# A change to a kernel

A Trainium2 kernel in Tile. Each change is traced through the code before it is run; then its result is given, and at the end why.

## The kernel

This version passes the check below.

~~~python
from contextlib import ExitStack
import concourse.bass as bass
import concourse.tile as tile
from concourse import mybir
from concourse.masks import make_identity
from concourse._compat import with_exitstack
F32 = mybir.dt.float32
AF = mybir.ActivationFunctionType
ALU = mybir.AluOpType
PSUM = bass.MemoryType.PSUM
DRAM = bass.MemoryType.DRAM
P = 128
EPS = 1e-5
@with_exitstack
def triangle_then_gated_row_kernel(ctx: ExitStack, tc: tile.TileContext, a: dict, out: bass.AP):
    nc = tc.nc
    x = a["x"].rearrange("b i j c -> (b i) j c")
    y = out.rearrange("b i j c -> (b i) j c")
    N, _, C = x.shape
    H = a["L0_conv_Wl"].shape[1]
    assert C == P and H == P and N % P == 0
    NB = N // P
    G = 64
    NG = N // G
    XR = 8
    KEEP = 2
    RG = 4
    A = 14
    cpool = ctx.enter_context(tc.tile_pool(name="const", bufs=1))
    dpool = ctx.enter_context(tc.tile_pool(name="scratch", bufs=1, space=DRAM))
    lr_d = dpool.tile([H, N, N, 2], F32, name="lr_d")
    core_d = dpool.tile([N, H, N], F32, name="core_d")
    rstd_d = dpool.tile([N, N], F32, name="rstd_d")
    def seq(ins):
        return tc.keep_in_program_order(ins)
    def const(shape, name):
        return cpool.tile(shape, F32, tag=name, name=name)
    def load(dst, src, queue=nc.sync):
        seq(queue.dma_start(out=dst, in_=src))
    def column(name, queue=nc.sync):
        t = const([P, 1], "col_" + name)
        load(t, a[name].rearrange("(p o) -> p o", o=1), queue)
        return t
    def matrix(name):
        t = const([P, P], "mat_" + name)
        load(t, a[name])
        return t
    chunks = [(kb, ig, c) for kb in range(NB) for ig in range(NG) for c in range(G // XR)]
    kept = {(NB - 1, ig): None for ig in range(NG - KEEP, NG)}
    end2 = ctx.enter_context(ExitStack())
    with ExitStack() as ctx2:
        lrp = ctx2.enter_context(tc.tile_pool(name="lr", bufs=2))
        inp = ctx2.enter_context(tc.tile_pool(name="p2in", bufs=3))
        loaded2 = {}
        def load_h(h):
            if h < H:
                t = inp.tile([P, NB, N, 2], F32, tag="lrh", name="lrh")
                src = lr_d[h].rearrange("(b p) i s -> p b (i s)", p=P)
                i1 = 2 * G * (NG - KEEP)
                dst = t.rearrange("p b i s -> p b (i s)")
                seq(nc.sync.dma_start(out=dst[:, :NB - 1], in_=src[:, :NB - 1]))
                seq(nc.sync.dma_start(out=dst[:, NB - 1, :i1], in_=src[:, NB - 1, :i1]))
                loaded2[h] = t
        with tc.tile_pool(name="p1x", bufs=6, side="right") as xp, \
             tc.tile_pool(name="p1w", bufs=3, side="right") as wp, \
             tc.tile_pool(name="p1s", bufs=5, side="right") as sp, \
             tc.tile_pool(name="p1t", bufs=2, space=PSUM) as tps, \
             tc.tile_pool(name="p1p", bufs=3, space=PSUM) as pps:
            NQ = XR // 4
            AHEAD = NQ + 4
            HS = H // 8
            loaded, normed = {}, {}
            lr, full = {}, []
            def load_chunk(n, queue=nc.sync):
                if n < len(chunks):
                    kb, ig, c = chunks[n]
                    i0 = ig * G + c * XR
                    xt = xp.tile([P, XR, C], F32, tag="xt", name="xt")
                    seq(queue.dma_start(
                        out=xt, in_=x[i0:i0 + XR, kb * P:(kb + 1) * P, :].rearrange("i k c -> k i c")
                    ))
                    loaded[n] = xt
            for n in range(2):
                load_chunk(n)
            stage = lrp.tile([P, H, G, 2], F32, tag="lr", name="stage").rearrange("p h i s -> p (h i s)")
            wst, wcat = stage[:, 0:4 * H], stage[:, 4 * H:8 * H]
            bst, bcat = stage[0:1, 8 * H:12 * H], stage[0:1, 12 * H:16 * H]
            m1, d = stage[:, 16 * H:17 * H], stage[:, 17 * H:17 * H + 1]
            sides = ("l", "r", "lg", "rg")
            for n, w in enumerate(sides):
                load(wst[:, n * H:(n + 1) * H], a["L0_conv_W" + w], nc.scalar)
            g0, b0 = column("L0_conv_norm_g", nc.scalar), column("L0_conv_norm_b", nc.scalar)
            for n, b in enumerate(sides):
                load(bst[:, n * H:(n + 1) * H], a["L0_conv_b" + b].rearrange("(o h) -> o h", o=1), nc.scalar)
            for n in range(2, 6):
                load_chunk(n, nc.scalar)
            ident = const([P, P], "ident")
            make_identity(nc, ident)
            avg = const([P, P], "avg")
            seq(nc.vector.memset(avg, 1.0 / P))
            mhalf = const([P, 16], "mhalf")
            seq(nc.vector.memset(mhalf, -0.5))
            warm = const([P, 1], "warm")
            seq(nc.scalar.activation(warm, mhalf[:, 0:1], AF.Sigmoid))
            wz = const([P, 4 * H], "wz")
            p1 = pps.tile([P, 2, 4 * H], F32, tag="pr", name="p1")
            def fold():
                for t, st in ((wcat, wst), (bcat, bst)):
                    for g in range(2):
                        seq(nc.vector.tensor_copy(
                            t[:, g * 2 * H:(g + 1) * 2 * H].rearrange("p (h s) -> p s h", s=2),
                            st[:, g * 2 * H:(g + 1) * 2 * H].rearrange("p (s h) -> p s h", s=2),
                        ))
                seq(nc.vector.tensor_sub(d, b0, g0))
                seq(nc.vector.tensor_scalar(m1, avg, d, None, ALU.mult))
                seq(nc.tensor.matmul(p1[:, 0], lhsT=m1, rhs=wcat, start=True, stop=False))
                seq(nc.tensor.matmul(p1[:, 0], lhsT=avg[0:1, :], rhs=bcat, start=False, stop=True))
            def weights():
                seq(nc.vector.scalar_tensor_tensor(wz, wcat, g0, p1[:, 0], ALU.mult, ALU.add))
            wc = const([P, C], "wc")
            bz = const([P, 1], "bz")
            later = []
            def after(kind, name):
                shape, view = ([P, 1], "(p o) -> p o") if kind == "col" else ([P, P], None)
                t = const(shape, kind + "_" + name)
                later.append((t, a[name].rearrange(view, o=1) if view else a[name]))
                return t
            go, bo = after("col", "L0_conv_onorm_g"), after("col", "L0_conv_onorm_b")
            wout0, bout0 = after("mat", "L0_conv_Wout"), after("col", "L0_conv_bout")
            wg0, bg0 = after("mat", "L0_conv_Wg"), after("col", "L0_conv_bg")
            wleft, bleft = after("mat", "L1_conv_W_left"), after("col", "L1_conv_b_left")
            weq, beq = after("mat", "L1_conv_W_eq"), after("col", "L1_conv_b_eq")
            wright, bright = after("mat", "L1_conv_W_right"), after("col", "L1_conv_b_right")
            wgate, bgate = after("mat", "L1_conv_W_gate"), after("col", "L1_conv_b_gate")
            wout1, bout1 = after("mat", "L1_conv_W_out"), after("col", "L1_conv_b_out")
            lns, lnb = const([P, C], "lns"), const([P, C], "lnb")
            later.append((lns, a["L1_conv_ln_scale"].partition_broadcast(P)))
            later.append((lnb, a["L1_conv_ln_bias"].partition_broadcast(P)))
            def late_weights():
                ps = tps.tile([P, 4, P], F32, tag="pt", name="pw")
                m2 = wp.tile([P, 4, C], F32, tag="z", name="m2")[:, 0]
                seq(nc.vector.tensor_scalar(m2, avg, go, -1.0, ALU.mult, ALU.mult))
                seq(nc.tensor.matmul(ps[:, 0], lhsT=m2, rhs=wout0, start=True, stop=True))
                seq(nc.vector.scalar_tensor_tensor(wc, wout0, go, ps[:, 0], ALU.mult, ALU.add))
                seq(nc.tensor.matmul(ps[:, 1, 0:1], lhsT=wout0, rhs=bo, start=True, stop=True))
                seq(nc.vector.tensor_add(bz, ps[:, 1, 0:1], bout0))
                seq(nc.vector.tensor_add(wleft, wleft, weq))
                seq(nc.vector.tensor_add(bleft, bleft, beq))
                for n, (w, b) in enumerate(((wleft, bleft), (wgate, bgate), (wright, bright))):
                    p4 = ps[:, 2, n:n + 1]
                    seq(nc.tensor.matmul(p4, lhsT=w, rhs=bout1, start=True, stop=True))
                    seq(nc.vector.tensor_sub(b, b, p4))
                seq(nc.vector.tensor_scalar(bright, bright, float(N), None, ALU.mult))
                seq(nc.vector.tensor_scalar(lns, lns, -1.0, None, ALU.mult))
            def stats(n, q, half):
                if q == 0 and half == 0:
                    normed[n] = [sp.tile(s, F32, tag=t, name=t) for t, s in
                                 (("st", [P, XR, 6]), ("mv", [P, XR, 2]), ("rs", [P, XR]), ("sh", [P, XR]))]
                st, mv, rs, sh = normed[n]
                r0 = 4 * q + 2 * half
                for r in range(r0, r0 + 2):
                    seq(nc.vector.bn_stats(st[:, r, :], loaded[n][:, r, :]))
                for r in range(r0, r0 + 2):
                    seq(nc.vector.bn_aggr(mv[:, r, :], st[:, r, :]))
            def powers(n, q):
                if q == NQ - 1:
                    _, mv, rs, sh = normed[n]
                    seq(nc.gpsimd.tensor_scalar(rs, mv[:, :, 1], EPS, 1.0, ALU.add, ALU.mult))
                    seq(nc.gpsimd.tensor_tensor(rs, rs, mhalf[:, :XR], ALU.pow))
                    seq(nc.gpsimd.tensor_tensor(sh, mv[:, :, 0], rs, ALU.mult))
                    seq(nc.gpsimd.tensor_scalar(sh, sh, -1.0, 1.0, ALU.mult, ALU.add))
            def scale(n, q):
                xt, (_, _, rs, sh) = loaded[n], normed[n]
                z = wp.tile([P, 4, C], F32, tag="z", name="z")
                for r in range(4):
                    rr = 4 * q + r
                    seq(nc.gpsimd.tensor_scalar(
                        z[:, r, :], xt[:, rr, :], rs[:, rr:rr + 1], sh[:, rr:rr + 1], ALU.mult, ALU.add
                    ))
                return z
            def front(z):
                pt = tps.tile([P, 4, P], F32, tag="pt", name="pt")
                for r in range(4):
                    seq(nc.tensor.transpose(pt[:, r, :], z[:, r, :], ident))
                zt = wp.tile([P, 4, P], F32, tag="zt", name="zt")
                seq(nc.scalar.copy(zt, pt))
                return zt
            def store_slice():
                if full:
                    kb, ig, hs, t = full.pop(0)
                    seq(nc.sync.dma_start(
                        out=lr_d[hs:hs + HS, kb * P:(kb + 1) * P, ig * G:(ig + 1) * G, :].rearrange(
                            "h k i s -> k h (i s)"),
                        in_=t[:, hs:hs + HS].rearrange("k h i s -> k h (i s)"),
                    ))
            def back(n, q, zt, half):
                kb, ig, c = chunks[n]
                if c == 0 and q == 0 and half == 0:
                    lr[kb, ig] = lrp.tile([P, H, G, 2], F32, tag="lr", name="lr")
                t = lr[kb, ig]
                pr = pps.tile([P, 2, 4 * H], F32, tag="pr", name="pr")
                for r in range(2):
                    seq(nc.tensor.matmul(pr[:, r, :], lhsT=zt[:, 2 * half + r, :], rhs=wz, start=True, stop=True))
                sg = wp.tile([P, 2, 2 * H], F32, tag="sg", name="sg")
                seq(nc.scalar.activation(sg, pr[:, :, 2 * H:], AF.Sigmoid))
                i0 = c * XR + 4 * q + 2 * half
                seq(nc.vector.tensor_tensor(
                    t[:, :, i0:i0 + 2, :],
                    pr[:, :, :2 * H].rearrange("k i (h s) -> k h i s", s=2),
                    sg.rearrange("k i (h s) -> k h i s", s=2),
                    ALU.mult,
                ))
                if c == G // XR - 1 and q == NQ - 1 and half == 1:
                    if (kb, ig) in kept:
                        kept[kb, ig] = t
                    else:
                        full.extend((kb, ig, hs, t) for hs in range(0, H, HS))
            steps = [(n, q) for n in range(len(chunks)) for q in range(NQ)]
            zs = {}
            for k in range(AHEAD):
                for half in range(2):
                    stats(*steps[k], half)
                if k == 1:
                    fold()
                if k == 2:
                    weights()
                if k < AHEAD - 1:
                    powers(*steps[k])
                if k == 1:
                    zs = {j: scale(*steps[j]) for j in range(2)}
                    zt = front(zs.pop(0))
            for k, (n, q) in enumerate(steps):
                ahead = None
                if k + 2 < len(steps):
                    zs[k + 2] = scale(*steps[k + 2])
                if k + AHEAD - 1 < len(steps):
                    powers(*steps[k + AHEAD - 1])
                for half in range(2):
                    back(n, q, zt, half)
                    if half == 0 and k + 1 < len(steps):
                        ahead = front(zs.pop(k + 1))
                    if k + AHEAD < len(steps):
                        stats(*steps[k + AHEAD], half)
                zt = ahead
                if q == NQ - 1:
                    del loaded[n], normed[n]
                    load_chunk(n + 6)
                store_slice()
                if k == 4:
                    for t, src in later:
                        load(t, src)
                if k == 20:
                    late_weights()
                if k == len(steps) - 2 * G // 4 + 16:
                    assert not full
                    for h in range(3):
                        load_h(h)
        rrp, spool, rp = (end2.enter_context(tc.tile_pool(name=n, bufs=b, side="right", reuse_waits="tile"))
                     for n, b in (("p2r", 2), ("stats", 1), ("rstd", 2)))
        with tc.tile_pool(name="p2out", bufs=2, side="right", reuse_waits="tile") as op, \
             tc.tile_pool(name="p2sq", bufs=1, side="right", reuse_waits="tile") as qp, \
             tc.tile_pool(name="p2ps", bufs=2, space=PSUM, reuse_waits="tile") as ps:
            csum = spool.tile([P, NB, N], F32, name="csum")
            csq = spool.tile([P, NB, N], F32, name="csq")
            seq(nc.vector.memset(csum, 0.0))
            seq(nc.vector.memset(csq, 0.0))
            right = {}
            def fill(h):
                if h < H:
                    t = loaded2[h]
                    rr = right[h] = rrp.tile([P, NB, N], F32, tag="rr", name="rr")
                    i1 = G * (NG - KEEP)
                    seq(nc.gpsimd.tensor_copy(rr[:, :NB - 1], t[:, :NB - 1, :, 1]))
                    seq(nc.gpsimd.tensor_copy(rr[:, NB - 1, :i1], t[:, NB - 1, :i1, 1]))
                    for (kb, ig), lrt in kept.items():
                        i = slice(ig * G, (ig + 1) * G)
                        seq(nc.gpsimd.tensor_copy(t[:, kb, i, 0], lrt[:, h, :, 0]))
                        seq(nc.gpsimd.tensor_copy(rr[:, kb, i], lrt[:, h, :, 1]))
            fill(0)
            for h in range(H):
                fill(h + 1)
                t, rr = loaded2.pop(h), right.pop(h)
                pc = ps.tile([P, NB, 512], F32, tag="pc", name="pc")
                for kb in range(NB):
                    for ib in range(NB):
                        seq(nc.tensor.matmul(
                            pc[:, ib, :N], lhsT=t[:, kb, ib * P:(ib + 1) * P, 0], rhs=rr[:, kb],
                            start=(kb == 0), stop=(kb == NB - 1),
                        ))
                ct = op.tile([P, NB, N], F32, tag="ct", name="ct")
                seq(nc.scalar.copy(ct, pc[:, :, :N]))
                sq = qp.tile([P, NB, N], F32, tag="sq", name="sq")
                seq(nc.scalar.activation(sq, ct, AF.Square))
                seq(nc.vector.tensor_add(csum, csum, ct))
                seq(nc.vector.tensor_add(csq, csq, sq))
                load_h(h + 3)
                queue = nc.sync if h < H - 3 else nc.scalar
                seq(queue.dma_start(out=core_d[:, h, :].rearrange("(b p) j -> p b j", p=P), in_=ct))
    with ExitStack() as ctx3:
        def pool(name, bufs, **kw):
            return ctx3.enter_context(tc.tile_pool(name=name, bufs=bufs, reuse_waits="tile", **kw))
        xip, fp, inp, op = pool("p3x", 4), pool("p3f", A + 4), pool("p3in", 3), pool("p3out", 3)
        wp, lp, sp = pool("p3w", 4), pool("p3l", 7), pool("p3s", 4)
        ps, ps2 = pool("p3ps", 4, space=PSUM), pool("p3ps2", 4, space=PSUM)
        def bank(name):
            return ps.tile([P, 512], F32, tag="bank", name=name)
        def work(name, pool=wp):
            return pool.tile([P, N], F32, tag=name, name=name)
        cols = [slice(b * P, (b + 1) * P) for b in range(NB)]
        lnsb = lns.unsqueeze(1).to_broadcast([P, NB, C])
        lnbb = lnb.unsqueeze(1).to_broadcast([P, NB, C])
        rows, yts, pair, quad, xin, cin = {}, {}, {}, {}, {}, {}
        def load_x(i0):
            if i0 < N:
                xt = xin[i0] = xip.tile([P, RG, NB, C], F32, tag="xt", name="xt")
                seq(nc.sync.dma_start(out=xt, in_=x[i0:i0 + RG].rearrange("i (b p) c -> p i b c", p=P)))
        def load_core(i0):
            if i0 < N:
                ct = inp.tile([P, RG, N], F32, tag="ct", name="ct")
                seq(nc.sync.dma_start(out=ct, in_=core_d[i0:i0 + RG].rearrange("i h j -> h i j")))
                rt = inp.tile([P, RG, N], F32, tag="rt", name="rt")
                seq(nc.sync.dma_start(
                    out=rt.rearrange("p i j -> p (i j)"),
                    in_=rstd_d[i0:i0 + RG].rearrange("i j -> (i j)").partition_broadcast(P),
                ))
                cin[i0] = ct, rt
        def rstd():
            def temp(tag, bufs):
                return rp.tile([P, N], F32, tag=tag, name=tag, bufs=bufs)
            w = [(temp("ve", NB), temp("r", NB)) for _ in range(NB)]
            for b, (ve, r) in enumerate(w):
                m = temp("m", 2)
                seq(nc.vector.scalar_tensor_tensor(m, csum[:, b], 1.0 / (H * H), csum[:, b], ALU.mult, ALU.mult))
                seq(nc.vector.scalar_tensor_tensor(ve, csq[:, b], 1.0 / H, m, ALU.mult, ALU.subtract))
                seq(nc.vector.tensor_scalar(ve, ve, 0.0, EPS, ALU.max, ALU.add))
                seq(nc.scalar.activation(r, ve, AF.Sqrt))
            for b, (ve, r) in enumerate(w):
                m = temp("m", 2)
                seq(nc.vector.reciprocal(m, r))
                seq(nc.vector.tensor_mul(r, m, m))
                seq(nc.vector.scalar_tensor_tensor(r, r, -0.5, ve, ALU.mult, ALU.mult))
                seq(nc.vector.scalar_tensor_tensor(r, r, 1.5, m, ALU.add, ALU.mult))
                seq(nc.gpsimd.dma_start(out=rstd_d[b * P:(b + 1) * P, :], in_=r))
        D = 10
        def front(f):
            r = rows.get(f - 2)
            if r:
                pg = bank("pg")
                seq(nc.tensor.matmul(pg[:, :N], lhsT=wg0, rhs=r["xT"], start=True, stop=True))
                gT = r["gT"] = work("gT", fp)
                seq(nc.scalar.activation(gT, pg[:, :N], AF.Sigmoid, bias=bg0))
            if f < N:
                if f % RG == 0:
                    load_x(f + 4 * RG)
                pxt = bank("pxt")
                for b, s in enumerate(cols):
                    seq(nc.tensor.transpose(pxt[:, s], xin[f // RG * RG][:, f % RG, b, :], ident))
                xT = work("xT", fp)
                seq(nc.scalar.copy(xT, pxt[:, :N]))
                rows[f] = {"xT": xT}
        def right_sums(m):
            q = quad[m]
            pq = bank("pq")
            seq(nc.tensor.matmul(pq[:, :4], lhsT=wright, rhs=q["tot"], start=True, stop=True))
            q["rsum"] = sp.tile([P, 4], F32, tag="rsum", name="rsum")
            seq(nc.vector.tensor_scalar(q["rsum"], pq[:, :4], bright, None, ALU.add))
        def scale_core(i):
            ct, rt = cin[i // RG * RG]
            cs = rows[i]["cs"] = work("cs")
            seq(nc.gpsimd.tensor_tensor(cs, ct[:, i % RG], rt[:, i % RG], ALU.mult))
        def layer0(i):
            r = rows[i]
            m, n = divmod(i, 4)
            if n == 0:
                quad[m] = {"tot": sp.tile([P, 4], F32, tag="tot", name="tot")}
            pr = bank("pr")
            seq(nc.tensor.matmul(pr[:, :N], lhsT=wc, rhs=r["cs"], start=True, stop=True))
            seq(nc.vector.scalar_tensor_tensor(pr[:, :N], pr[:, :N], bz, r["gT"], ALU.add, ALU.mult))
            x1T = r["x1T"] = work("x1T", lp)
            seq(nc.vector.scalar_tensor_tensor(
                x1T, pr[:, :N], bout1, r["xT"], ALU.add, ALU.add, accum_out=quad[m]["tot"][:, n:n + 1]
            ))
        def out_matrix(i):
            wo = rows[i]["wo"] = wp.tile([P, C], F32, tag="wo", name="wo")
            m, n = divmod(i, 4)
            seq(nc.scalar.activation(wo, wout1, AF.Copy, scale=quad[m]["rsum"][:, n:n + 1]))
        def gated_left(i):
            r = rows[i]
            pg2, pl = bank("pg2"), bank("pl")
            seq(nc.tensor.matmul(pg2[:, :N], lhsT=wgate, rhs=r["x1T"], start=True, stop=True))
            seq(nc.tensor.matmul(pl[:, :N], lhsT=wleft, rhs=r["x1T"], start=True, stop=True))
            g2 = work("g2")
            seq(nc.scalar.activation(g2, pg2[:, :N], AF.Sigmoid, bias=bgate))
            u = r["u"] = work("u", lp)
            seq(nc.vector.scalar_tensor_tensor(u, pl[:, :N], bleft, g2, ALU.add, ALU.mult))
        def layer1(i, py):
            r = rows[i]
            r["py"] = py
            for s in cols:
                seq(nc.tensor.matmul(py[:, s], lhsT=r["u"][:, s], rhs=r["wo"], start=True, stop=False))
                seq(nc.tensor.matmul(
                    py[:, s], lhsT=r["x1T"][:, s], rhs=ident, start=False, stop=True, is_transpose=True
                ))
        def stats1(i):
            py = rows[i]["py"]
            m, n = divmod(i, 2)
            if n == 0:
                pair[m] = [sp.tile(s, F32, tag=k, name=k) for k, s in
                           (("mv", [P, 2, NB, 2]), ("rs", [P, 2, NB]), ("nm", [P, 2, NB]))]
            mv, rs, nm = pair[m]
            st = sp.tile([P, NB, 6], F32, tag="st", name="st")
            for b in range(NB):
                seq(nc.vector.bn_stats(st[:, b, :], py[:, cols[b]]))
            for b in range(NB):
                seq(nc.vector.bn_aggr(mv[:, n, b, :], st[:, b, :]))
            if n == 1:
                seq(nc.gpsimd.tensor_scalar(rs, mv[:, :, :, 1], EPS, 1.0, ALU.add, ALU.mult))
                seq(nc.gpsimd.tensor_tensor(
                    rs, rs, mhalf[:, :2 * NB].rearrange("p (a b) -> p a b", b=NB), ALU.pow
                ))
                seq(nc.gpsimd.tensor_tensor(nm, mv[:, :, :, 0], rs, ALU.mult))
                seq(nc.gpsimd.tensor_scalar(rs, rs, -1.0, 0.0, ALU.mult, ALU.add))
        def norm1(i):
            m, n = divmod(i, 2)
            mv, rs, nm = pair[m]
            py = rows[i]["py"]
            for b, s in enumerate(cols):
                seq(nc.scalar.activation(
                    py[:, s], py[:, s], AF.Identity, bias=nm[:, n, b:b + 1], scale=rs[:, n, b:b + 1]
                ))
        def last(i):
            i0, n = i // RG * RG, i % RG
            if n == 0:
                yts[i] = op.tile([P, RG, NB, C], F32, tag="yt", name="yt")
            yt = yts[i0][:, n]
            py = rows.pop(i)["py"]
            seq(nc.vector.tensor_tensor(yt, py[:, :N].rearrange("p (b c) -> p b c", b=NB), lnsb, ALU.mult))
            seq(nc.gpsimd.tensor_tensor(yt, yt, lnbb, ALU.add))
        def store(i0):
            seq(nc.sync.dma_start(out=y[i0:i0 + RG].rearrange("i (b p) c -> p i b c", p=P), in_=yts.pop(i0)))
        for i0 in range(0, 4 * RG, RG):
            load_x(i0)
        f = 0
        for t in range(N + 3):
            while f < min(N + 2, t + max(2, A - t // 3)):
                if f == 6:
                    rstd()
                    load_core(0)
                    load_core(RG)
                front(f)
                f += 1
            if t % RG == 0:
                load_core(t + 2 * RG)
            if t < N:
                scale_core(t)
            if t >= D:
                last(t - D)
            if t >= 6 and (t - 6) % 4 == 0:
                right_sums((t - 6) // 4)
            if 2 <= t < N + 2:
                layer0(t - 2)
            if t >= 6:
                out_matrix(t - 6)
            if t >= 3:
                gated_left(t - 3)
            if t >= 7:
                layer1(t - 7, ps2.tile([P, 512], F32, tag="py", name="py"))
                stats1(t - 7)
            if t >= 9:
                norm1(t - 9)
            if t >= D and (t - D) % RG == RG - 1:
                store(t - D - RG + 1)
        for i in range(N - 3, N):
            out_matrix(i)
        for i in range(N - 4, N):
            layer1(i, ps2.tile([P, 512], F32, tag="py", name="py") if i == N - 4 else bank("py"))
        last(N - 7)
        for i in range(N - 4, N):
            stats1(i)
            if i < N - 2:
                norm1(i - 2)
                last(i - 2)
        for i in range(N - 4, N):
            norm1(i)
            last(i)
            if i == N - 4:
                store(N - 8)
            seq(nc.sync.dma_start(
                out=y[i].rearrange("(b p) c -> p b c", p=P), in_=yts[N - RG][:, i % RG]
            ))
_INS = [
    "x",
    "L0_conv_norm_g", "L0_conv_norm_b", "L0_conv_Wl", "L0_conv_bl", "L0_conv_Wlg", "L0_conv_blg",
    "L0_conv_Wr", "L0_conv_br", "L0_conv_Wrg", "L0_conv_brg", "L0_conv_onorm_g", "L0_conv_onorm_b",
    "L0_conv_Wout", "L0_conv_bout", "L0_conv_Wg", "L0_conv_bg",
    "L1_conv_W_left", "L1_conv_b_left", "L1_conv_W_right", "L1_conv_b_right", "L1_conv_W_gate",
    "L1_conv_b_gate", "L1_conv_W_eq", "L1_conv_b_eq", "L1_conv_W_out", "L1_conv_b_out",
    "L1_conv_ln_scale", "L1_conv_ln_bias",
]
def kernel(**inputs):
    import numpy as np
    import concourse.bacc as bacc
    from concourse.bass_utils import run_bass_kernel_spmd
    nc = bacc.Bacc("TRN2", target_bir_lowering=False, num_devices=1)
    arrays, aps = {}, {}
    for name in _INS:
        v = np.ascontiguousarray(inputs[name])
        arrays[f"in_{name}_dram"] = v
        aps[name] = nc.dram_tensor(f"in_{name}_dram", v.shape, mybir.dt.from_np(v.dtype), kind="ExternalInput").ap()
    out = nc.dram_tensor("out_0_dram", inputs["x"].shape, F32, kind="ExternalOutput").ap()
    with tile.TileContext(nc, schedule_with_timeline_sim=True) as tc:
        triangle_then_gated_row_kernel(tc, aps, out)
    r = run_bass_kernel_spmd(nc, [arrays], core_ids=[0])
    return r.results[0]["out_0_dram"]
~~~

## The check

Each version is built for the chip and then run in the instruction-level simulator with its race detector on. The run must end, and the outputs must be finite and agree with the reference within bounds. A version can fail by a data race, a semaphore race, a deadlock, NaN or inf, wrong values, a read of memory that it has not written, or a refusal by the build. The simulator fills memory that was never written with NaN and refuses most reads of bytes that still belong to an earlier tile. Tile gives a tile its slot at its first write; tiles of one tag take their slots in the order in which the code first writes them, while other ready work may be reordered; a deadlock over slots is found when the kernel is built.

## Change 1, to the kernel above

~~~diff
--- before.py
+++ after.py
@@ -26,11 +26,14 @@
     KEEP = 2
     RG = 4
     A = 14
+    TR = 24
     cpool = ctx.enter_context(tc.tile_pool(name="const", bufs=1))
     dpool = ctx.enter_context(tc.tile_pool(name="scratch", bufs=1, space=DRAM))
     lr_d = dpool.tile([H, N, N, 2], F32, name="lr_d")
     core_d = dpool.tile([N, H, N], F32, name="core_d")
     rstd_d = dpool.tile([N, N], F32, name="rstd_d")
+    xt_d = dpool.tile([C, N, NB, P], F32, name="xt_d")
+    nd_d = dpool.tile([N, N], F32, name="nd_d")
     def seq(ins):
         return tc.keep_in_program_order(ins)
     def const(shape, name):
@@ -62,8 +65,10 @@
                 seq(nc.sync.dma_start(out=dst[:, NB - 1, :i1], in_=src[:, NB - 1, :i1]))
                 loaded2[h] = t
         with tc.tile_pool(name="p1x", bufs=6, side="right") as xp, \
-             tc.tile_pool(name="p1w", bufs=3, side="right") as wp, \
+             tc.tile_pool(name="p1w", bufs=2, side="right") as wp, \
              tc.tile_pool(name="p1s", bufs=5, side="right") as sp, \
+             tc.tile_pool(name="p1z", bufs=4, side="right") as ztp, \
+             tc.tile_pool(name="p1d", bufs=2, side="right") as dp, \
              tc.tile_pool(name="p1t", bufs=2, space=PSUM) as tps, \
              tc.tile_pool(name="p1p", bufs=3, space=PSUM) as pps:
             NQ = XR // 4
@@ -155,8 +160,8 @@
             def stats(n, q, half):
                 if q == 0 and half == 0:
                     normed[n] = [sp.tile(s, F32, tag=t, name=t) for t, s in
-                                 (("st", [P, XR, 6]), ("mv", [P, XR, 2]), ("rs", [P, XR]), ("sh", [P, XR]))]
-                st, mv, rs, sh = normed[n]
+                                 (("st", [P, XR, 6]), ("mv", [P, XR, 2]), ("rs", [P, XR]), ("sd", [P, XR]))]
+                st, mv, _, _ = normed[n]
                 r0 = 4 * q + 2 * half
                 for r in range(r0, r0 + 2):
                     seq(nc.vector.bn_stats(st[:, r, :], loaded[n][:, r, :]))
@@ -164,27 +169,39 @@
                     seq(nc.vector.bn_aggr(mv[:, r, :], st[:, r, :]))
             def powers(n, q):
                 if q == NQ - 1:
-                    _, mv, rs, sh = normed[n]
-                    seq(nc.gpsimd.tensor_scalar(rs, mv[:, :, 1], EPS, 1.0, ALU.add, ALU.mult))
-                    seq(nc.gpsimd.tensor_tensor(rs, rs, mhalf[:, :XR], ALU.pow))
-                    seq(nc.gpsimd.tensor_tensor(sh, mv[:, :, 0], rs, ALU.mult))
-                    seq(nc.gpsimd.tensor_scalar(sh, sh, -1.0, 1.0, ALU.mult, ALU.add))
-            def scale(n, q):
-                xt, (_, _, rs, sh) = loaded[n], normed[n]
+                    _, mv, rs, sd = normed[n]
+                    kb, ig, c = chunks[n]
+                    if c == 0:
+                        nds[kb, ig] = dp.tile([P, G], F32, tag="nd", name="nd")
+                    nd = nds[kb, ig][:, c * XR:(c + 1) * XR]
+                    seq(nc.gpsimd.tensor_scalar(sd, mv[:, :, 1], EPS, 1.0, ALU.add, ALU.mult))
+                    seq(nc.gpsimd.tensor_tensor(rs, sd, mhalf[:, :XR], ALU.pow))
+                    seq(nc.gpsimd.tensor_tensor(sd, sd, rs, ALU.mult))
+                    seq(nc.gpsimd.tensor_tensor(nd, mv[:, :, 0], sd, ALU.subtract))
+            def shift(n, q):
+                kb, ig, c = chunks[n]
                 z = wp.tile([P, 4, C], F32, tag="z", name="z")
                 for r in range(4):
                     rr = 4 * q + r
-                    seq(nc.gpsimd.tensor_scalar(
-                        z[:, r, :], xt[:, rr, :], rs[:, rr:rr + 1], sh[:, rr:rr + 1], ALU.mult, ALU.add
-                    ))
+                    nd = nds[kb, ig][:, c * XR + rr:c * XR + rr + 1]
+                    seq(nc.gpsimd.tensor_scalar(z[:, r, :], loaded[n][:, rr, :], nd, None, ALU.subtract))
                 return z
-            def front(z):
+            def front(n, q, z):
                 pt = tps.tile([P, 4, P], F32, tag="pt", name="pt")
                 for r in range(4):
                     seq(nc.tensor.transpose(pt[:, r, :], z[:, r, :], ident))
-                zt = wp.tile([P, 4, P], F32, tag="zt", name="zt")
+                zt = zts[n, q] = ztp.tile([P, 4, P], F32, tag="zt", name="zt")
                 seq(nc.scalar.copy(zt, pt))
-                return zt
+            def store_zt(n, q):
+                kb, ig, c = chunks[n]
+                i0 = ig * G + c * XR + 4 * q
+                seq(nc.sync.dma_start(out=xt_d[:, i0:i0 + 4, kb, :], in_=zts.pop((n, q))))
+            def store_nd(kb, ig):
+                pt = tps.tile([P, 4, P], F32, tag="pt", name="pt")
+                seq(nc.tensor.transpose(pt[:G, 0], nds.pop((kb, ig)), ident))
+                ndt = dp.tile([G, P], F32, tag="ndt", name="ndt")
+                seq(nc.scalar.copy(ndt, pt[:G, 0]))
+                seq(nc.sync.dma_start(out=nd_d[ig * G:(ig + 1) * G, kb * P:(kb + 1) * P], in_=ndt))
             def store_slice():
                 if full:
                     kb, ig, hs, t = full.pop(0)
@@ -193,23 +210,28 @@
                             "h k i s -> k h (i s)"),
                         in_=t[:, hs:hs + HS].rearrange("k h i s -> k h (i s)"),
                     ))
-            def back(n, q, zt, half):
+            def back(n, q, half):
                 kb, ig, c = chunks[n]
                 if c == 0 and q == 0 and half == 0:
                     lr[kb, ig] = lrp.tile([P, H, G, 2], F32, tag="lr", name="lr")
                 t = lr[kb, ig]
                 pr = pps.tile([P, 2, 4 * H], F32, tag="pr", name="pr")
                 for r in range(2):
-                    seq(nc.tensor.matmul(pr[:, r, :], lhsT=zt[:, 2 * half + r, :], rhs=wz, start=True, stop=True))
+                    seq(nc.tensor.matmul(
+                        pr[:, r, :], lhsT=zts[n, q][:, 2 * half + r, :], rhs=wz, start=True, stop=True
+                    ))
                 sg = wp.tile([P, 2, 2 * H], F32, tag="sg", name="sg")
-                seq(nc.scalar.activation(sg, pr[:, :, 2 * H:], AF.Sigmoid))
-                i0 = c * XR + 4 * q + 2 * half
-                seq(nc.vector.tensor_tensor(
-                    t[:, :, i0:i0 + 2, :],
-                    pr[:, :, :2 * H].rearrange("k i (h s) -> k h i s", s=2),
-                    sg.rearrange("k i (h s) -> k h i s", s=2),
-                    ALU.mult,
-                ))
+                for r in range(2):
+                    rr = 4 * q + 2 * half + r
+                    rs = normed[n][2][:, rr:rr + 1]
+                    seq(nc.scalar.activation(sg[:, r], pr[:, r, 2 * H:], AF.Sigmoid, scale=rs))
+                    seq(nc.vector.scalar_tensor_tensor(
+                        t[:, :, c * XR + rr, :],
+                        pr[:, r, :2 * H].rearrange("k (h s) -> k h s", s=2),
+                        rs,
+                        sg[:, r].rearrange("k (h s) -> k h s", s=2),
+                        ALU.mult, ALU.mult,
+                    ))
                 if c == G // XR - 1 and q == NQ - 1 and half == 1:
                     if (kb, ig) in kept:
                         kept[kb, ig] = t
@@ -217,6 +239,7 @@
                         full.extend((kb, ig, hs, t) for hs in range(0, H, HS))
             steps = [(n, q) for n in range(len(chunks)) for q in range(NQ)]
             zs = {}
+            nds, zts = {}, {}
             for k in range(AHEAD):
                 for half in range(2):
                     stats(*steps[k], half)
@@ -227,24 +250,25 @@
                 if k < AHEAD - 1:
                     powers(*steps[k])
                 if k == 1:
-                    zs = {j: scale(*steps[j]) for j in range(2)}
-                    zt = front(zs.pop(0))
+                    zs = {j: shift(*steps[j]) for j in range(2)}
+                    front(*steps[0], zs.pop(0))
             for k, (n, q) in enumerate(steps):
-                ahead = None
                 if k + 2 < len(steps):
-                    zs[k + 2] = scale(*steps[k + 2])
+                    zs[k + 2] = shift(*steps[k + 2])
                 if k + AHEAD - 1 < len(steps):
                     powers(*steps[k + AHEAD - 1])
                 for half in range(2):
-                    back(n, q, zt, half)
+                    back(n, q, half)
                     if half == 0 and k + 1 < len(steps):
-                        ahead = front(zs.pop(k + 1))
+                        front(*steps[k + 1], zs.pop(k + 1))
                     if k + AHEAD < len(steps):
                         stats(*steps[k + AHEAD], half)
-                zt = ahead
                 if q == NQ - 1:
                     del loaded[n], normed[n]
                     load_chunk(n + 6)
+                    if chunks[n][2] == G // XR - 1:
+                        store_nd(*chunks[n][:2])
+                store_zt(n, q)
                 store_slice()
                 if k == 4:
                     for t, src in later:
@@ -299,8 +323,8 @@
     with ExitStack() as ctx3:
         def pool(name, bufs, **kw):
             return ctx3.enter_context(tc.tile_pool(name=name, bufs=bufs, reuse_waits="tile", **kw))
-        xip, fp, inp, op = pool("p3x", 4), pool("p3f", A + 4), pool("p3in", 3), pool("p3out", 3)
-        wp, lp, sp = pool("p3w", 4), pool("p3l", 7), pool("p3s", 4)
+        xp, fp, inp, op = pool("p3x", 7), pool("p3f", A + 4), pool("p3in", 3), pool("p3out", 3)
+        wp, sp, late = pool("p3w", 4), pool("p3s", 4), []
         ps, ps2 = pool("p3ps", 4, space=PSUM), pool("p3ps2", 4, space=PSUM)
         def bank(name):
             return ps.tile([P, 512], F32, tag="bank", name=name)
@@ -309,11 +333,26 @@
         cols = [slice(b * P, (b + 1) * P) for b in range(NB)]
         lnsb = lns.unsqueeze(1).to_broadcast([P, NB, C])
         lnbb = lnb.unsqueeze(1).to_broadcast([P, NB, C])
-        rows, yts, pair, quad, xin, cin = {}, {}, {}, {}, {}, {}
+        rows, yts, pair, quad, xin, xts, cin = {}, {}, {}, {}, {}, {}, {}
         def load_x(i0):
-            if i0 < N:
-                xt = xin[i0] = xip.tile([P, RG, NB, C], F32, tag="xt", name="xt")
-                seq(nc.sync.dma_start(out=xt, in_=x[i0:i0 + RG].rearrange("i (b p) c -> p i b c", p=P)))
+            if i0 < TR:
+                xt = xin[i0] = xp.tile([P, RG, N], F32, tag="xt", name="xn")
+                seq(nc.sync.dma_start(
+                    out=xt.rearrange("p i (b c) -> p i b c", b=NB),
+                    in_=x[i0:i0 + RG].rearrange("i (b p) c -> p i b c", p=P),
+                ))
+            elif i0 < N:
+                xt = xts[i0] = xp.tile([P, RG, N], F32, tag="xt", name="xt")
+                seq(nc.sync.dma_start(
+                    out=xt.rearrange("p i j -> p (i j)"),
+                    in_=nd_d[i0:i0 + RG].rearrange("i j -> (i j)").partition_broadcast(P),
+                ))
+        def add_x(i0):
+            if TR <= i0 < N:
+                seq(nc.gpsimd.dma_start(
+                    out=xts[i0].rearrange("p i j -> p (i j)"),
+                    in_=xt_d[:, i0:i0 + RG].rearrange("c i b k -> c (i b k)"), accum_op=ALU.add,
+                ))
         def load_core(i0):
             if i0 < N:
                 ct = inp.tile([P, RG, N], F32, tag="ct", name="ct")
@@ -350,13 +389,17 @@
                 gT = r["gT"] = work("gT", fp)
                 seq(nc.scalar.activation(gT, pg[:, :N], AF.Sigmoid, bias=bg0))
             if f < N:
-                if f % RG == 0:
+                i0, n = f // RG * RG, f % RG
+                if n == 0:
                     load_x(f + 4 * RG)
-                pxt = bank("pxt")
-                for b, s in enumerate(cols):
-                    seq(nc.tensor.transpose(pxt[:, s], xin[f // RG * RG][:, f % RG, b, :], ident))
-                xT = work("xT", fp)
-                seq(nc.scalar.copy(xT, pxt[:, :N]))
+                if f >= TR:
+                    xT = xts[i0][:, n]
+                else:
+                    xT = work("xT", fp)
+                    pxt = bank("pxt")
+                    for s in cols:
+                        seq(nc.tensor.transpose(pxt[:, s], xin[i0][:, n, s], ident))
+                    seq(nc.scalar.copy(xT, pxt[:, :N]))
                 rows[f] = {"xT": xT}
         def right_sums(m):
             q = quad[m]
@@ -376,7 +419,7 @@
             pr = bank("pr")
             seq(nc.tensor.matmul(pr[:, :N], lhsT=wc, rhs=r["cs"], start=True, stop=True))
             seq(nc.vector.scalar_tensor_tensor(pr[:, :N], pr[:, :N], bz, r["gT"], ALU.add, ALU.mult))
-            x1T = r["x1T"] = work("x1T", lp)
+            x1T = r["x1T"] = work("x1T", late[0])
             seq(nc.vector.scalar_tensor_tensor(
                 x1T, pr[:, :N], bout1, r["xT"], ALU.add, ALU.add, accum_out=quad[m]["tot"][:, n:n + 1]
             ))
@@ -391,7 +434,7 @@
             seq(nc.tensor.matmul(pl[:, :N], lhsT=wleft, rhs=r["x1T"], start=True, stop=True))
             g2 = work("g2")
             seq(nc.scalar.activation(g2, pg2[:, :N], AF.Sigmoid, bias=bgate))
-            u = r["u"] = work("u", lp)
+            u = r["u"] = work("u", late[0])
             seq(nc.vector.scalar_tensor_tensor(u, pl[:, :N], bleft, g2, ALU.add, ALU.mult))
         def layer1(i, py):
             r = rows[i]
@@ -440,17 +483,22 @@
             seq(nc.sync.dma_start(out=y[i0:i0 + RG].rearrange("i (b p) c -> p i b c", p=P), in_=yts.pop(i0)))
         for i0 in range(0, 4 * RG, RG):
             load_x(i0)
-        f = 0
+        f, added = 0, TR
         for t in range(N + 3):
             while f < min(N + 2, t + max(2, A - t // 3)):
                 if f == 6:
                     rstd()
+                    end2.close()
+                    late.append(pool("p3l", 7, side="right"))
                     load_core(0)
                     load_core(RG)
                 front(f)
                 f += 1
             if t % RG == 0:
                 load_core(t + 2 * RG)
+            if added <= f + 8:
+                add_x(added)
+                added += RG
             if t < N:
                 scale_core(t)
             if t >= D:
~~~

### Trace

1. Hunks in order.
- Constants: `TR = 24`; DRAM tiles `xt_d [C,N,NB,P]` and `nd_d [N,N]`.
- Phase 1 pools: `p1w` goes from 3 to 2 bufs; new `p1z` (4) holds tag `zt`, new `p1d` (2) holds `nd` and `ndt`.
- `stats`/`powers`: `sh` becomes `sd`; `nd` = mean − std goes into a [P,64] tile per (kb, ig).
- `scale` becomes `shift`; `front` files its result in `zts`; `store_zt` and `store_nd` are new.
- `back`: per-row sigmoid with `scale=rs`, then a per-row `scalar_tensor_tensor`.
- Loops: new calls, `nds` and `zts`.
- Phase 3 pools: `p3x` has 7 bufs; `p3l` moves to the right side after `end2.close()`.
- `load_x` splits at `TR`; `add_x` accumulates by DMA on gpsimd; `front` skips the transposes for f >= 24.

2. Algebra. Old z was (x−m)·rs + 1. `sd` first holds var+eps, then `sd*rs`, which is the std; `nd` = m − std. `shift` gives x − nd = (x−m) + std. Times rs this is (x−m)·rs + 1, the same operand `wz` was folded for. The product is linear and `pr` has k on its partitions, as does `rs` [P, XR], so scaling after the matmul is exact apart from rounding. Both the sigmoid's `scale=rs` and the vector op's first `ALU.mult` apply it. The values agree.

3. Operands of `back`. `pr[:, r, :2*H]` is [P,256], viewed [P,128,2]; `sg[:, r]` likewise; the output `t[:, :, c*XR+rr, :]` is [P,128,2]. The vector op has one PSUM tensor and one SBUF tensor, which satisfies the Trainium skill's PSUM rule of at most one PSUM tensor input. Each r has its own 2 KiB bank, so ScalarE on r=1 beside VectorE on r=0 meets no shared bank. Within one r, the vector op waits for `sg`.

4. Lifetime of `rs`: it now lives until `back(n)`. `sp` has 5 bufs. At step (n,0), `stats` reaches step k+6 = (n+3,0), so chunks n to n+3 are live: four. `del normed[n]` follows both halves. It fits.

5. `nd` before use. Prologue k=1: `powers(0,1)` runs, then `shift` for steps 0 and 1. Main k=0 shifts step 2 = chunk 1, whose `powers` ran at prologue k=3. k=2 shifts step 4 = chunk 2; `powers` on step 5 ran at k=0. Group change: a group has 16 steps; group g+2's `nd` is first written at step 16g+28, and `store_nd(g)` reads and pops at 16g+15. Two slots suffice, and all 64 columns are written by then.

6. Could two `z` slots jam? z(k+2) needs z(k) free; `front(k)` read it in step k−1. At k=20, `m2` also takes tag `z`: z(21) was read by `front` in step 20, so m2 takes its slot while z(22) holds the other. z(23) then takes the slot m2 frees after its matmul, which depends only on consts loaded at k=4. Even if z(23) waited for z(22), `front(22)` on TensorE needs nothing from gpsimd's shift(23). No cycle.

7. `zt`: 4 slots. `front(k+1)` reuses zt(k−3), whose store was queued at the end of step k−3. On the sync queue that store follows `load_chunk(n+6)`, which waits only for chunk n's reads, already issued two steps before. The last step's `zts.pop` leaves nothing over.

8. `store_nd`: transpose of [128,64] into `pt[:G,0]`, [64,128], with the 128×128 identity; the copy reads only those 64 partitions, and the DMA shape is [64,128] on both sides. PSUM stays at 2 + 6 = 8 banks. The SBUF of the changed phase 1 pools, `p1w` with `p1z` and `p1d`, is 16384 + 1536 = 17920 bytes against 18432 before: smaller.

9. Reconstruction. `xt_d[:, i0:i0+4, kb, :]` receives z transposed as [c, i, k]; its tail flattens as (i b k), with j = b·128+k, the order in which `nd_d` rows flatten. So nd + z = x transposed: right. Accumulation in a DMA needs SWDGE per the Trainium skill, and `add_x` uses `nc.gpsimd`; both sides are F32, so there is no cast.

10. The skill warns that an accumulating DMA beside another access of the same bytes loses writes unless the earlier DMA's semaphore is awaited. The nd broadcast (sync) and the add (gpsimd) name the same tile `xts[i0]`, so the tracked write-after-write dependency puts a completion wait between them. The readers, `wg0`'s matmul and `layer0`, are tracked after the add, provided it is traced first.

11. Is it traced first? t=0: f ends at 14, 24 <= 22 is false; `load_x(28)` has been called by front(12). t=1: f=15, false. t=2: f=16, `add_x(24)`. The first read of xT(24) comes in front(26), far later. After the first trip f rises by at most one per t while `added` may rise by 4, so adds stay about 8 rows ahead. `load_x(added)` came at front(added−16), before f reaches added−8, so `xts[i0]` exists. At the end `TR <= i0 < N` guards it.

12. `p3x` slots: group i0 reuses group i0−28. `load_x(28)` at front(12) needs transposes 0..3, done. The first reuse of an accumulated tile is `load_x(52)` at front(36), t=34; row 27's last reader `layer0(27)` is at t=29. Steady state: load at t=i0−17, last reader at t=i0−23. Never ahead of its release, so the sync queue cannot stall for ever. gpsimd's `add_x(24)` waits for a sync load behind `load_core(0)`, whose `rstd_d` writes come earlier on gpsimd.

13. `end2.close()` at f=6: `rstd()` is the last user of `csum`, `csq` and `rp`, traced just before. The p2out and p2sq pools above them on the right are closed, so the right side unwinds in order. The left pools stay open, but ctx2's left pools were already closed under open right ones. `p3l` reuses those bytes with waits per tile; `late[0]` is first used by `layer0` at t=2, after the append at t=0. No `lp` or `xip` name remains. Phase 3 totals near 130 KiB if N is 256; N is not printed.

14. Weighing: no fault was met. The riskiest new access is the accumulating DMA into `xts[i0]`, closed by its sharing one tracked tile with the nd load and by `if added <= f + 8`. The residual doubt lies in closing a pool midway and in the builder's handling of `accum_op`. The forecast is that it passes.

Verdict before the run: it passes the check (chance of passing: 82 in 100).

### Result

The version passed the check. It also gave the right result on a Trainium2 chip.

## Why change 1 passed

A near version deadlocked:

~~~text
DeadlockException: Deadlock detected!
Tile xt_16219 (needed by I-16224, InstTensorCopy from kernel.py::402) is waiting for a slot of tag 'xt' (without tag= or offset=, a tile's tag is its name) of pool 'p3x' (bufs=8); all of that tag's slots are held by xn_16055, xn_16057, xn_16092, xt_16059, xt_16094, xt_16178, xt_16180, xt_16217.
Tile cs_16300 (needed by I-16301, InstTensorTensor from kernel.py::413) is waiting for a slot of tag 'cs' (without tag= or offset=, a tile's tag is its name) of pool 'p3w' (bufs=4); all of that tag's slots are held by cs_16238, cs_16249, cs_16261, cs_16269.
[cut]
~~~

From that version to this one:

~~~diff
--- before.py
+++ after.py
@@ -324,6 +324,6 @@
         def pool(name, bufs, **kw):
             return ctx3.enter_context(tc.tile_pool(name=name, bufs=bufs, reuse_waits="tile", **kw))
-        xp, fp, inp, op = pool("p3x", 8), pool("p3f", A + 4), pool("p3in", 3), pool("p3out", 3)
-        wp, lp, sp = pool("p3w", 4), pool("p3l", 7), pool("p3s", 4)
+        xp, fp, inp, op = pool("p3x", 7), pool("p3f", A + 4), pool("p3in", 3), pool("p3out", 3)
+        wp, sp, late = pool("p3w", 4), pool("p3s", 4), []
         ps, ps2 = pool("p3ps", 4, space=PSUM), pool("p3ps2", 4, space=PSUM)
         def bank(name):
@@ -393,8 +393,8 @@
                 if n == 0:
                     load_x(f + 4 * RG)
-                    if f < TR:
-                        xts[f] = xp.tile([P, RG, N], F32, tag="xt", name="xt")
-                xT = xts[i0][:, n]
-                if f < TR:
+                if f >= TR:
+                    xT = xts[i0][:, n]
+                else:
+                    xT = work("xT", fp)
                     pxt = bank("pxt")
                     for s in cols:
@@ -420,5 +420,5 @@
             seq(nc.tensor.matmul(pr[:, :N], lhsT=wc, rhs=r["cs"], start=True, stop=True))
             seq(nc.vector.scalar_tensor_tensor(pr[:, :N], pr[:, :N], bz, r["gT"], ALU.add, ALU.mult))
-            x1T = r["x1T"] = work("x1T", lp)
+            x1T = r["x1T"] = work("x1T", late[0])
             seq(nc.vector.scalar_tensor_tensor(
                 x1T, pr[:, :N], bout1, r["xT"], ALU.add, ALU.add, accum_out=quad[m]["tot"][:, n:n + 1]
@@ -435,5 +435,5 @@
             g2 = work("g2")
             seq(nc.scalar.activation(g2, pg2[:, :N], AF.Sigmoid, bias=bgate))
-            u = r["u"] = work("u", lp)
+            u = r["u"] = work("u", late[0])
             seq(nc.vector.scalar_tensor_tensor(u, pl[:, :N], bleft, g2, ALU.add, ALU.mult))
         def layer1(i, py):
@@ -489,4 +489,6 @@
                 if f == 6:
                     rstd()
+                    end2.close()
+                    late.append(pool("p3l", 7, side="right"))
                     load_core(0)
                     load_core(RG)
~~~

The tight place is the slots of tag `xt` in `p3x`. The near version put three kinds of tile there: raw `xn` loads, the accumulated `xt` loads, and the transposed rows below `TR`, four rows to a tile, live until `layer0`.

At t=0 `front` runs to f=14. By `front(12)` the live tiles are transposed groups 0, 4, 8, raw groups 12, 16, 20, and loaded groups 24, 28: eight, matching the three `xn` and five `xt` in the message. The copy for row 12 needs a ninth; the message's InstTensorCopy is likely that copy. Group 0 is freed only after `layer0(3)` at t=5, and its matmul comes on TensorE after `front(14)`, whose `pg` matmul reads row 12. That closes the cycle, so `cs` fills its four slots too.

Here `xT = work("xT", fp)` sends each transposed row to `p3f`. A raw group then frees its `xt` slot once its transposes have read it; group 28 takes group 0's. `p3f` has A + 4 = 18 slots, and rows t−2 to f−1 peak at 16, at t=2. The accumulated groups peak at seven, 24 to 48, at t=28, equal to `pool("p3x", 7)`; group 52 is loaded at t=34, after `layer0(27)` at t=29.

The rule, from the code and the message: a tag's slot must be freed by work that does not follow the waiting write.

The trace in hindsight. The forecast was right. Step 12 decided it: it pairs each `p3x` load with the last reader of the slot it takes, and its times (t=34 against t=29, i0−17 against i0−23) recount correctly. No step's conclusion is found false. Step 6 is inexact where it says that the matmul on `m2` depends only on consts loaded at k=4: it also needs `avg`, set by a memset, and a `pt` slot for `pw`, which the copy of `front(20)` frees, so there is still no cycle. It did not count the 18 slots of `p3f` for `xT`, where rows below `TR` now live; the count is at most 16. Step 13's space figure rests on a guess of N = 256, which is not printed. The pass settles the doubt in step 14 that the builder accepts `accum_op` and the pool closed midway; the right result on the chip was reported separately.

To carry over. When tiles of different lifetimes share one tag, list the live ones at the deepest point of the prefetch, and check that the next write's slot is freed by work queued before it.
